# A change to a kernel

A Trainium2 kernel in raw Bass. Each change is traced through the code before it is run; then its result is given, and at the end why.

## The inputs

From the reference program:

~~~python
kernel_name = 'mk_prb_d1_jaxref_r8_f0dc4b'
~~~

The reference program's inputs, by name, type and shape:

~~~text
L0_attn_x: float32 [16, 256, 128]
L0_attn_in_proj_w: float32 [384, 128]
L0_attn_in_proj_b: float32 [384]
L0_attn_out_w: float32 [128, 128]
L0_attn_out_b: float32 [128]
L0_ffn_router_w: float32 [4, 128, 4]
L0_ffn_router_b: float32 [4, 4]
L0_ffn_ln_g: float32 [4, 4, 128]
L0_ffn_ln_b: float32 [4, 4, 128]
L0_ffn_w1: float32 [4, 4, 128, 512]
L0_ffn_b1: float32 [4, 4, 512]
L0_ffn_w2: float32 [4, 4, 512, 128]
L0_ffn_b2: float32 [4, 4, 128]
~~~

## The kernel

This version passes the check below. Parts that the changes do not touch are left out, as marked.

~~~python
import concourse.bass as bass
from concourse import mybir
from contextlib import ExitStack
def attention_and_experts_kernel(
    nc: bass.Bass,
    x_dram: bass.AP,
    in_proj_w: bass.AP,
    in_proj_b: bass.AP,
    out_w: bass.AP,
    out_b: bass.AP,
    router_w: bass.AP,
    router_b: bass.AP,
# ... lines 13 to 19 left out
):
# ... lines 21 to 26 left out
    B, S, D = x_dram.shape
    P = 128
    TB = S // P
    NT = B * TB
    L, E, _, F = w1_dram.shape
    FC = F // P
    GT = 4
    NG = NT // GT
    GN = GT * P
    EPS = 1e-5
# ... lines 37 to 39 left out
    SEL = TOP + 1
    CH = 4
    HC = NH // CH
    QC = HC * TOP
    SCALE = float(HD) ** -0.5
    HIGH = 0xFFFFF000
    K_TOP = 2
    LX = 2
    NX = LX * NG
    x_v = x_dram.rearrange("b (t p) h -> p (b t) h", p=P)
    out_v = out_dram.rearrange("b (t p) h -> p (b t) h", p=P)
    ctx = ExitStack()
    with ctx:
        def sb(name, shape, dt=fp32):
            return ctx.enter_context(nc.sbuf_tensor(name, shape, dt))
        def sem(name):
            return ctx.enter_context(nc.semaphore(name))
        x_in = sb("x_in", [P, NT, D])
        xn_all = sb("xn_all", [P, NT, D])
        state = sb("state", [P, NT, D])
        raw = sb("raw", [P, L * E * 2 * F])
        raw_v = raw[:].rearrange("p (l w e f) -> p l w e f", w=2, e=E, f=F)
        w1_raw = raw_v[:, :, 0]
        w2_raw = raw_v[:, :, 1]
        w1_hi = sb("w1_hi", [P, E, F], fp32r)
        w1_lo = sb("w1_lo", [P, E, F], fp32r)
        w1_gs = [sb(f"w1_g{i}", [P, F]) for i in range(2)]
        w2 = sb("w2", [P, E, FC, D])
        NB1 = L * E * FC
        COL_G, COL_B, COL_B1, COL_QKV = 0, L * E, 2 * L * E, 2 * L * E + NB1
# ... lines 70 to 76 stand in the diff
        rw_hi = sb("rw_hi", [P, LE1], fp32r)
        rw_lo = sb("rw_lo", [P, LE1], fp32r)
        rb = sb("rb", [P, LE1])
        rw_sum = sb("rw_sum", [P, LE1])
        b2 = sb("b2", [E, L + 1, D])
        proj = sb("proj", [P, 4, D])
# ... lines 83 to 88 stand in the diff
        slot = sb("slot", [P, SEL])
# ... lines 90 to 96 stand in the diff
        xT_lo = [sb(f"xT_lo{i}", [P, GN], fp32r) for i in range(2)]
        hid = [sb(f"hid{i}", [P, FC, GN]) for i in range(2)]
        stats = sb("stats", [P, GT, 6])
        mv = sb("mv", [P, GT, 2])
        ve = sb("ve", [P, GT])
        sd = sb("sd", [P, GT])
# ... lines 103 to 109 left out
        place = sb("place", [P, GT, E])
        chosen = sb("chosen", [P, GT, E])
        two = sb("two", [P, GT])
# ... lines 113 to 123 stand in the diff
        lane2 = sb("lane2", [P, GT, 2])
        mean = sb("mean", [P, GT])
        dev = sb("dev", [P, GT, D])
        q0 = sb("q0", [P, GT, D])
        q_hi = sb("q_hi", [P, GT, D])
# ... lines 129 to 133 left out
        var = sb("var", [P, GT])
        sqs = [sb(f"sqs{i}", [P, GT]) for i in range(7)]
        norm2 = sb("norm2", [P, GT])
# ... lines 137 to 142 left out
        root0 = sb("root0", [P, GT])
# ... lines 144 to 159 left out
        onehotT = [carve(S) for _ in range(2)]
# ... lines 161 to 164 left out
        mx = carve(CH)
# ... lines 166 to 171 left out
        ctxT = carve(SEL)
        res = carve(D)
        meanT = [carve(SEL) for _ in range(2)]
        bank = [ctx.enter_context(nc.psum_tensor(f"bank{i}", [P, GN], fp32)) for i in range(8)]
        h_ps = [bank[0], bank[1], bank[2], bank[0]]
        y_ps = bank[3:5]
        a_ps, t_ps, m_ps = bank[5], bank[6], bank[7]
        ld_x = [sem(f"ld_x{g}") for g in range(NG)]
        ld_rows = sem("ld_rows")
        ld_w1, ld_w2 = ([sem(f"ld_w{w}_{l}") for l in range(L)] for w in (1, 2))
        ld_proj, ld_small = sem("ld_proj"), sem("ld_small")
        pool_seq = sem("pool_seq")
        pool_const = sem("pool_const")
        pool_w2 = sem("pool_w2")
        pool_bias = sem("pool_bias")
        pool_alone = sem("pool_alone")
        pool_sd0 = sem("pool_sd0")
        pool_grp = sem("pool_grp")
        pool_sd = sem("pool_sd")
# ... lines 191 to 200 stand in the diff
        dve_xhat = sem("dve_xhat")
# ... lines 202 to 206 left out
        dve_y = sem("dve_y")
        dve_square = sem("dve_square")
        dve_xn = sem("dve_xn")
        pe_setup = sem("pe_setup")
        pe_b1 = sem("pe_b1")
# ... lines 212 to 215 left out
        pe_h = [sem(f"pe_h{f}") for f in range(FC)]
        pe_y = sem("pe_y")
        act_h = [sem(f"act_h{f}") for f in range(FC)]
        act_th = sem("act_th")
        act_seq = sem("act_seq")
        act_xn0 = sem("act_xn0")
# ... lines 222 to 225 left out
        act_kv = sem("act_kv")
        dve_onehot = sem("dve_onehot")
        pe_xq = sem("pe_xq")
# ... lines 229 to 239 left out
        dve_cx = sem("dve_cx")
# ... lines 241 to 244 left out
        dve_final = sem("dve_final")
        st_out = sem("st_out")
        class Own:
# ... lines 248 to 256 left out
            def wait(self, n=None):
                n = self.n if n is None else n
                if n > 0:
                    self.eng.wait_ge(self.s, n)
            def clear(self):
# ... lines 262 to 267 stand in the diff
            def load_x(g):
                sp.dma_start(x_in[:, g * GT:(g + 1) * GT, :],
                             x_v[:, g * GT:(g + 1) * GT, :]).then_inc(ld_x[g], 16)
            load_x(0)
            sp.dma_start(rows[COL_G:COL_B, :], ln_g.rearrange("l e h -> (l e) h")).then_inc(ld_rows, 16)
            sp.dma_start(rows[COL_B:COL_B1, :], ln_b.rearrange("l e h -> (l e) h")).then_inc(ld_rows, 16)
            sp.dma_start(rows[COL_B1:COL_QKV, :],
                         b1_dram.rearrange("l e (c p) -> (l e c) p", p=P)).then_inc(ld_rows, 16)
            sp.dma_start(rows[COL_QKV:NCOL, :],
# ... lines 277 to 292 stand in the diff
            act.dma_start(rw[:, 0:L * E], router_w.rearrange("l h e -> h l e")).then_inc(ld_small, 16)
            act.dma_start(rb[:, 0:L * E],
# ... lines 295 to 318 stand in the diff
            def keep_xbT(b2_):
                act.wait_ge(pe_row, b2_)
                nc.scalar.copy(xbT[:], t_ps[:, S:2 * S]).then_inc(act_xbT, 1)
            def keep_kv(b2_, s):
                act.wait_ge(pe_kv, b2_)
                nc.scalar.activation(kT[s][:], t_ps[:, 0:S], ACT.Identity,
                                     bias=cols[:, COL_QKV + 1:COL_QKV + 2])
                nc.scalar.copy(v[s][:].rearrange("p t h -> p (t h)"), t_ps[:, S:2 * S]).then_inc(act_kv, 1)
            def keep_res(b1):
                act.wait_ge(pe_res, b1)
                nc.scalar.copy(res[0:SEL, :], a_ps[0:SEL, 0:D]).then_inc(act_res, 1)
            def exponentials(b1):
                act.wait_ge(dve_mx, b1)
                for c in range(CH):
                    ins = nc.scalar.activation(
                        prob[0:QC, c, :], (a_ps, m_ps)[c // 2][0:QC, (c % 2) * S:(c % 2 + 1) * S], ACT.Exp,
                        bias=nmx[0:QC, c:c + 1], scale=SCALE, accum_out=den[0:QC, c:c + 1])
                ins.then_inc(act_exp, 1)
# ... lines 337 to 354 stand in the diff
                            act.wait_ge(pe_y, c[e])
                        act.wait_ge(pe_h[f], c[e])
                        nc.scalar.activation(
                            hid[e % 2][:, f, :], h_ps[f][:], ACT.Gelu,
                            bias=bias_l[:, e * FC + f:e * FC + f + 1],
                        ).then_inc(act_h[f], 1)
                    if attend and e == 0:
                        keep_xbT(b2_)
                        keep_res(b1)
                    if attend and e == 1:
# ... lines 365 to 383 stand in the diff
            own = Own(pool, pool_seq)
            def select(t, compare, fill, base, pattern, mult):
                return own(nc.gpsimd.affine_select(out=t, in_=t, compare_op=compare, fill=fill, base=base,
# ... lines 387 to 392 stand in the diff
            own(nc.gpsimd.memset(mean_col[:], 1.0 / S))
            own(nc.gpsimd.memset(top_row[:], 1.0))
            own(nc.gpsimd.memset(half[:], 0.5))
            own(nc.gpsimd.memset(rw[:, L * E:], 0.0))
            own(nc.gpsimd.memset(rb[:, L * E:], 0.0))
            own(nc.gpsimd.memset(b2[:, L, :], 0.0))
            own(nc.gpsimd.iota(slot[:], pattern=[[1, SEL]], base=0, channel_multiplier=0,
# ... lines 400 to 405 stand in the diff
            own(nc.gpsimd.memset(top_row[:, TOP:SEL], 0.0))
            own.wait()
# ... lines 408 to 419 stand in the diff
                nc.gpsimd.tensor_copy(xn_all[:, bass.ds(tile, GT), :], xn[:]).then_inc(pool_xn, 1)
            def take(tile, s):
# ... lines 422 to 434 stand in the diff
                nc.gpsimd.tensor_copy(state[:, bass.ds(tile, GT), :], grp[s][:]).then_inc(pool_store, 1)
            def bring(row, s):
                nc.gpsimd.tensor_copy(xb[s][:], xn_all[:, bass.ds(row * TB, TB), :])
# ... lines 438 to 505 stand in the diff
            own = Own(dve, dve_seq)
            def wide(t, n, m=D):
                return t.unsqueeze(2).to_broadcast([P, n, m])
            def exact_variance(tile):
                xg = x_in[:, bass.ds(tile, GT), :]
# ... lines 511 to 570 left out
            def exact_remainder():
                last = [None] * GT
# ... lines 573 to 580 left out
            def exact_quotient(g1):
# ... lines 582 to 586 left out
                dve.wait_ge(dve_xn, g1)
                k = own(V.tensor_tensor(rem[:], xn[:], xn[:], ALU.mult))
                own.wait(k)
                k = own(V.tensor_reduce(win[:], rem[:].rearrange("p t (w k) -> p t w k", w=4), X, ALU.add))
                own.wait(k)
                own(V.tensor_reduce(norm2[:], win[:], X, ALU.add), dve_square)
            def exact_norm(count, tile):
                dve.wait_ge(pool_root, count)
# ... lines 595 to 602 stand in the diff
                own(V.tensor_tensor(w1_lo[:, e], w1_g[:], w1_hi[:, e].bitcast(fp32), ALU.subtract), dve_w1)
            def group_stats(s, n2):
                dve.wait_ge(pool_grp, n2)
# ... lines 606 to 612 left out
            def normalise(s, n1, n2):
                dve.wait_ge(pool_sd, n2)
                own(V.reciprocal(rsd[:], sd[:]))
                own.wait()
                if n1 is not None:
                    dve.wait_ge(pe_xT, n1)
                for t in range(GT):
                    ins = V.tensor_scalar(xhat[:, t], grp[s][:, t], mv[:, t, 0:1], rsd[:, t:t + 1],
                                          ALU.subtract, ALU.mult)
                    own(ins, dve_xhat) if t == GT - 1 else own(ins)
            def split_xT(s, n2):
                dve.wait_ge(pe_xT, n2)
                own(V.tensor_copy(xT_hi[s][:], t_ps[:]))
                own.wait()
                own(V.tensor_tensor(xT_lo[s][:], t_ps[:], xT_hi[s][:].bitcast(fp32), ALU.subtract), dve_xT)
            def rank_experts(s, n2, col):
# ... lines 629 to 693 left out
            def keep_xq(b2_, s):
                dve.wait_ge(pe_xq, b2_)
                own(V.tensor_copy(xqT[:], t_ps[:, 0:SEL]))
                own(V.tensor_copy(meanT[s][:, TOP:SEL], t_ps[:, SEL:SEL + 1]))
                own(V.tensor_copy(onehotT[s][0:SEL, :], t_ps[0:SEL, P:P + S]), dve_xq)
            def spread_q(b2_, s):
                dve.wait_ge(pe_q, b2_)
                own(V.tensor_scalar(qT[:, 0:TOP], t_ps[:, 0:TOP], cols[:, COL_QKV:COL_QKV + 1], None, ALU.add))
                own.wait()
                own(V.tensor_tensor(qbd[s][:], qT[:, 0:TOP].unsqueeze(1).to_broadcast([P, NH, TOP]),
                                    heads[:], ALU.mult), dve_qbd)
# ... lines 705 to 721 left out
            def pick_heads(b1):
# ... lines 723 to 728 left out
                own(V.tensor_scalar(ctxT[:, 0:TOP], cx[:], cols[:, COL_QKV + 2:COL_QKV + 3], None,
                                    ALU.add), dve_cx)
            def add_attention(b1, tile):
                dve.wait_ge(pe_out, b1)
# ... lines 733 to 804 stand in the diff
                    maxima(b1)
                elif s == 0:
                    exact_root(n1)
# ... lines 808 to 863 stand in the diff
            pe.wait_ge(pool_const, 1)
            pe.wait_ge(ld_rows, 64)
            T.transpose(t_ps[:, 0:NCOL], rows[0:NCOL, :], ident[0:NCOL, 0:NCOL]).then_inc(pe_setup, 1)
            pe.wait_ge(ld_small, 64)
            T.matmul(y_ps[0][:, 0:LE1], ones[:], rw[:], start=True, stop=True).then_inc(pe_setup, 1)
            pe.wait_ge(dve_setup, 1)
            def transpose_x(n2, n1, b2_=None):
                pe.wait_ge(dve_xhat, n2)
                if n1 is not None:
                    pe.wait_ge(dve_xT, n1)
                if b2_ is not None:
                    pe.wait_ge(act_kv, b2_)
# ... lines 876 to 878 left out
            def route(s, n2, n1, col, b1=None):
# ... lines 880 to 891 left out
            def transpose_comb(s, n2):
                pe.wait_ge(dve_comb, n2)
                for t in range(GT):
                    ins = T.transpose(m_ps[0:E, t * P:(t + 1) * P], comb[s][:, t], ident[:])
                ins.then_inc(pe_combT, 1)
            def second_bias(n1, l):
                pe.wait_ge(pool_const, 1)
# ... lines 899 to 905 stand in the diff
                for f in range(FC):
                    if f == 0:
                        pe.wait_ge(act_h[FC - 1], c)
                    elif f == FC - 1:
                        pe.wait_ge(act_h[0], c1)
                    else:
                        pe.wait_ge(act_h[f], c)
# ... lines 913 to 915 left out
                    T.matmul(h_ps[f][:], lo, xT_hi[s][:], start=False, stop=True).then_inc(pe_h[f], 1)
            def outputs(e, c1, c2, w):
                pe.wait_ge(dve_y, c1)
                pe.wait_ge(pool_w2, w)
# ... lines 920 to 926 left out
            def row_first(b2_, s):
                pe.wait_ge(pool_row, b2_)
                for a in range(TB):
                    T.transpose(t_ps[:, a * P:(a + 1) * P], eb[s][:, a], ident[:])
                for a in range(TB):
                    ins = T.transpose(t_ps[:, S + a * P:S + (a + 1) * P], xb[s][:, a], ident[:])
                ins.then_inc(pe_row, 1)
            def row_kv(b2_):
                pe.wait_ge(act_xbT, b2_)
                pe.wait_ge(dve_onehot, b2_)
                T.matmul(t_ps[:, 0:S], projT[:, 1], xbT[:], start=True, stop=True)
                for a in range(TB):
                    ins = T.matmul(t_ps[:, S + a * D:S + (a + 1) * D], xbT[:, a * P:(a + 1) * P],
                                   projT[:, 2], start=True, stop=True)
                ins.then_inc(pe_kv, 1)
            def row_select(s):
                for a in range(TB):
                    T.transpose(t_ps[0:SEL, (1 + a) * P:(2 + a) * P], onehot[:, a], ident[:])
                for a in range(TB):
                    T.matmul(t_ps[:, 0:SEL], xb[s][:, a], onehot[:, a], start=(a == 0), stop=(a == TB - 1))
                for a in range(TB):
                    ins = T.matmul(t_ps[:, SEL:SEL + 1], xb[s][:, a], mean_col[:], start=(a == 0), stop=(a == TB - 1))
                ins.then_inc(pe_xq, 1)
            def row_q(b2_):
                pe.wait_ge(dve_xq, b2_)
                T.matmul(t_ps[:, 0:SEL], projT[:, 0], xqT[:], start=True, stop=True).then_inc(pe_q, 1)
# ... lines 953 to 959 left out
            def transpose_prob(b1):
                pe.wait_ge(dve_prob, b1)
                for a, ps in enumerate((a_ps, m_ps)):
                    for c in range(CH):
                        ins = T.transpose(ps[:, c * QC:(c + 1) * QC], prob[0:QC, c, a * P:(a + 1) * P],
                                          ident[0:QC, 0:QC])
                ins.then_inc(pe_pT, 1)
            def contexts(b1, s):
# ... lines 968 to 970 left out
                T.matmul(a_ps[:, 0:NH * TOP], v[s][:, 1], pT[:, 1], start=False, stop=True).then_inc(pe_cx, 1)
            def results(b1, s):
                T.matmul(a_ps[0:SEL, 0:D], meanT[s][:], ident[:], start=True, stop=False)
                T.matmul(a_ps[0:SEL, 0:D], top_row[:], ob[:], start=False, stop=False)
                T.matmul(a_ps[0:SEL, 0:D], ctxT[:], projT[:, 3], start=False, stop=True).then_inc(pe_res, 1)
            def spread_results(b1, s):
                pe.wait_ge(act_res, b1)
                for a in range(TB):
# ... lines 979 to 996 stand in the diff
                    pe.wait_ge(dve_qbd, b1)
                    row_first(b2_, 1 - s)
                    pe.wait_ge(dve_cx, b1)
# ... lines 1000 to 1005 left out
                if attend:
                    pe.wait_ge(dve_out, b1)
                    pe.wait_ge(dve_z, n1)
                    row_scores(s)
                    row_kv(b2_)
                hidden(s, 2, c[3], c[4], w[2])
                outputs(1, c[2], c[3], w[1])
# ... lines 1013 to 1055 stand in the diff
_INS = ["L0_attn_x", "L0_attn_in_proj_w", "L0_attn_in_proj_b", "L0_attn_out_w", "L0_attn_out_b",
        "L0_ffn_router_w", "L0_ffn_router_b", "L0_ffn_ln_g", "L0_ffn_ln_b", "L0_ffn_w1", "L0_ffn_b1",
# ... lines 1058 to 1074 left out
~~~

## The check

Each version is built for the chip and then run in the instruction-level simulator with its race detector on. The run must end, and the outputs must be finite and agree with the reference within bounds. A version can fail by a data race, a semaphore race, a deadlock, NaN or inf, wrong values, a read of memory that it has not written, or a refusal by the build. The simulator fills memory that was never written with NaN and refuses most reads of bytes that still belong to an earlier tile. The race detector takes semaphore waits and drains, with what follows from them, as order. Queue order serves between TensorE's matmuls and transposes, except in the row-tile case below; on another engine it does not order a compute instruction's write after an earlier compute instruction's read, whatever the distance. It also counts as data races, when nothing orders them, two engines on one PSUM bank and 32-partition quadrant, reads included; two matmuls from different row tiles of one tiling mode into one bank and quadrant; and two Pool instructions in which different Q7 cores both read or both write the same 16 partitions, the cores being counted from each operand's start partition. A wait on an engine's compute instruction covers its earlier compute instructions. Most reads of SBUF or PSUM bytes last written under another tensor's name are refused, padding included.

## Change 1, to the kernel above

~~~diff
--- before.py
+++ after.py
@@ -70,7 +70,9 @@
         NCOL = COL_QKV + 3
         rows = sb("rows", [P, P])
         cols = sb("cols", [P, NCOL])
-        bias1 = sb("bias1", [P, NB1])
+        ln_b_diag = sb("ln_b_diag", [P, L * E, L * E])
+        bias_rows = sb("bias_rows", [L * E, F])
+        bias1 = sb("bias1", [P, L * E, FC])
         bias_l = sb("bias_l", [P, E * FC])
         LE1 = (L + 1) * E
         rw = sb("rw", [P, LE1])
@@ -83,6 +85,7 @@
         projT = sb("projT", [P, 4, D])
         ob = sb("ob", [1, D])
         ident = sb("ident", [P, P])
+        eye = sb("eye", [P, L * E, L * E])
         ones = sb("ones", [P, P])
         before4 = sb("before4", [P, E, E])
         before = sb("before", [P, TB, S])
@@ -90,7 +93,7 @@
         heads = sb("heads", [P, NH, TOP])
         mean_col = sb("mean_col", [P, 1])
         top_row = sb("top_row", [1, SEL])
-        half = sb("half", [P, NT])
+        half = sb("half", [P, GT])
         grp = [sb(f"grp{i}", [P, GT, D]) for i in range(2)]
         xhat = sb("xhat", [P, GT, D])
         xT_hi = [sb(f"xT_hi{i}", [P, GN], fp32r) for i in range(2)]
@@ -113,11 +116,12 @@
         comb = [sb(f"comb{i}", [P, GT, E]) for i in range(2)]
         combT = sb("combT", [E, GN])
         stats0 = sb("stats0", [P, GT, 6])
-        mv0 = sb("mv0", [P, NT, 2])
-        ve0 = sb("ve0", [P, NT])
-        sd0 = sb("sd0", [P, NT])
-        rsd0 = sb("rsd0", [P, NT])
-        nmean0 = sb("nmean0", [P, NT])
+        mv0 = sb("mv0", [P, GT, 2])
+        ve0 = sb("ve0", [P, GT])
+        sd0 = sb("sd0", [P, GT])
+        rsd0 = sb("rsd0", [P, GT])
+        nmean0 = sb("nmean0", [P, GT])
+        x_dev = sb("x_dev", [P, GT, D])
         lane = sb("lane", [P, GT, 16])
         lane8 = sb("lane8", [P, GT, 2, 4])
         lane4 = sb("lane4", [P, GT, 4])
@@ -191,10 +195,13 @@
         pool_root = sem("pool_root")
         pool_xn = sem("pool_xn")
         pool_store = sem("pool_store")
+        pool_out = sem("pool_out")
         dve_seq = sem("dve_seq")
         dve_setup = sem("dve_setup")
         dve_var0 = sem("dve_var0")
         dve_rsd0 = sem("dve_rsd0")
+        dve_diag = sem("dve_diag")
+        dve_brow = sem("dve_brow")
         dve_b1 = sem("dve_b1")
         dve_w1 = sem("dve_w1")
         dve_var = sem("dve_var")
@@ -262,6 +269,11 @@
                 self.wait()
                 self.eng.sem_clear(self.s)
                 self.n = 0
+        def load_w2(eng, l):
+            eng.dma_start(w2_raw[:, l].rearrange("p e (c h) -> p e c h", h=D),
+                          w2_dram[l].rearrange("e (c p) h -> p e c h", p=P)).then_inc(ld_w2[l], 16)
+        def snap(eng, x):
+            return x if isinstance(x, int) else eng.snap(x)
         block = ctx.enter_context(nc.Block())
         @block.sync
         def _(sp):
@@ -277,16 +289,24 @@
                          in_proj_b.rearrange("(c p) -> c p", p=P)).then_inc(ld_rows, 16)
             def load_w1(l):
                 sp.dma_start(w1_raw[:, l], w1_dram[l].rearrange("e p f -> p e f")).then_inc(ld_w1[l], 16)
+            load_x(1)
             load_w1(0)
-            for g in range(1, NG):
+            for g in range(2, NG):
                 load_x(g)
+            sp.dma_start(proj[:, 0:3, :], in_proj_w.rearrange("(c p) h -> p c h", p=P)).then_inc(ld_proj, 16)
+            sp.dma_start(proj[:, 3, :], out_w).then_inc(ld_proj, 16)
             for l in range(1, L):
                 load_w1(l)
-            for g in range(NG):
-                sp.wait_ge(dve_final, g + 1)
-                sp.dma_start(out_v[:, g * GT:(g + 1) * GT, :],
-                             x_in[:, g * GT:(g + 1) * GT, :]).then_inc(st_out, 16)
-            sp.wait_ge(st_out, 16 * NG)
+            for l in range(1, L):
+                load_w2(sp, l)
+            with sp.Fori(0, NG - 1) as g:
+                sp.wait_ge(pool_out, sp.snap(g + 2))
+                sp.dma_start(out_v[:, bass.ds(g * GT, GT), :], x_in[:, bass.ds(g * GT, GT), :]).then_inc(st_out, 16)
+            for t in range(GT):
+                tile = (NG - 1) * GT + t
+                sp.wait_ge(dve_final, t + 1)
+                sp.dma_start(out_v[:, tile, :], x_in[:, tile, :]).then_inc(st_out, 16)
+            sp.wait_ge(st_out, 16 * (NG - 1 + GT))
         @block.scalar
         def _(act):
             own = Own(act, act_seq)
@@ -295,24 +315,19 @@
                           router_b.rearrange("l e -> (l e)").partition_broadcast(P)).then_inc(ld_small, 16)
             act.dma_start(b2[:, 0:L, :], b2_dram.rearrange("l e h -> e l h")).then_inc(ld_small, 16)
             act.dma_start(ob[:], out_b.unsqueeze(0)).then_inc(ld_small, 16)
-            def load_w2(l):
-                act.dma_start(w2_raw[:, l].rearrange("p e (c h) -> p e c h", h=D),
-                              w2_dram[l].rearrange("e (c p) h -> p e c h", p=P)).then_inc(ld_w2[l], 16)
-            load_w2(0)
-            act.dma_start(proj[:, 0:3, :], in_proj_w.rearrange("(c p) h -> p c h", p=P)).then_inc(ld_proj, 16)
-            act.dma_start(proj[:, 3, :], out_w).then_inc(ld_proj, 16)
-            for l in range(1, L):
-                load_w2(l)
+            load_w2(act, 0)
             for f in range(FC):
                 act.sem_inc(act_h[f], 1)
-            def first_norm(g):
-                tiles = range(g * GT, (g + 1) * GT)
-                for t in tiles:
-                    own(nc.scalar.activation(state[:, t], x_in[:, t], ACT.Identity, bias=nmean0[:, t:t + 1]))
-                own.wait()
-                for t in tiles:
-                    ins = nc.scalar.activation(state[:, t], state[:, t], ACT.Identity, scale=rsd0[:, t:t + 1])
-                    own(ins, act_xn0) if t == tiles[-1] else own(ins)
+            def first_norm(g1, tile):
+                act.wait_ge(dve_rsd0, g1)
+                xs = x_in[:, bass.ds(tile, GT), :]
+                for t in range(GT):
+                    own(nc.scalar.activation(x_dev[:, t], xs[:, t], ACT.Identity, bias=nmean0[:, t:t + 1]))
+                own.wait()
+                for t in range(GT):
+                    ins = nc.scalar.activation(state[:, bass.ds(tile, GT), :][:, t], x_dev[:, t], ACT.Identity,
+                                               scale=rsd0[:, t:t + 1])
+                    own(ins, act_xn0) if t == GT - 1 else own(ins)
             def weigh(n2):
                 act.wait_ge(dve_arg, n2)
                 nc.scalar.activation(th[:], arg[:], ACT.Tanh).then_inc(act_th, 1)
@@ -337,18 +352,13 @@
             def keep_pT(b1):
                 act.wait_ge(pe_pT, b1)
                 nc.scalar.copy(pT[:, 1, :], m_ps[:, 0:NH * TOP]).then_inc(act_pT, 1)
-            def layers(first, last, attend):
-                with act.Fori(first, last) as l:
-                    act.wait_ge(pool_bias, nc.scalar.snap(l + 1))
-                    with act.Fori(0, NG // 2) as i:
-                        for s in range(2):
-                            step(l, i, s, attend)
-            def step(l, i, s, attend):
+            def step(l, i, s, last):
                 n = l * NG + i * 2 + s
-                c = [nc.scalar.snap(n * E + k) for k in range(1, E + 1)]
-                n2 = nc.scalar.snap(n + 2)
-                if attend:
-                    b1, b2_ = nc.scalar.snap(n - (NX - 1)), nc.scalar.snap(n - (NX - 2))
+                attend = l >= LX
+                c = [snap(act, n * E + k) for k in range(1, E + 1)]
+                n2 = snap(act, n + 2)
+                if attend:
+                    b1, b2_ = snap(act, n - (NX - 1)), snap(act, n - (NX - 2))
                 for e in range(E):
                     for f in range(FC):
                         if f == 0:
@@ -365,19 +375,27 @@
                         keep_kv(b2_, 1 - s)
                     if attend and e == 2:
                         exponentials(b1)
+                    if l == 0 and not last and e == 1:
+                        first_norm(snap(act, n + 3), snap(act, n * GT + 2 * GT))
                 if attend:
                     keep_pT(b1)
                 weigh(n2)
-            act.wait_ge(dve_rsd0, 1)
-            first_norm(0)
+            first_norm(1, 0)
             weigh(1)
-            act.wait_ge(dve_rsd0, 2)
-            for g in range(1, NG):
-                first_norm(g)
-            layers(0, LX, False)
-            keep_xbT(1)
-            keep_kv(1, 0)
-            layers(LX, L, True)
+            first_norm(2, GT)
+            for l in range(L):
+                act.wait_ge(pool_bias, l + 1)
+                own.clear()
+                with act.Fori(0, NG // 2 - 1) as i:
+                    for s in range(2):
+                        step(l, i, s, last=False)
+                        if l == 0:
+                            own.clear()
+                for s in range(2):
+                    step(l, NG // 2 - 1, s, last=True)
+                    if l == LX - 1 and s == 1:
+                        keep_xbT(1)
+                        keep_kv(1, 0)
             keep_res(B + 1)
         @block.gpsimd
         def _(pool):
@@ -387,6 +405,7 @@
                                                    pattern=pattern, channel_multiplier=mult))
             own(nc.gpsimd.memset(ident[:], 0.0))
             own(nc.gpsimd.memset(ones[:], 1.0))
+            own(nc.gpsimd.memset(eye[:], 1.0))
             own(nc.gpsimd.memset(before4[:], 0.0))
             own(nc.gpsimd.memset(before[:], 0.0))
             own(nc.gpsimd.memset(heads[:], 1.0))
@@ -400,6 +419,7 @@
                                allow_small_or_imprecise_dtypes=True))
             own.wait()
             select(ident[:], ALU.not_equal, 1.0, 0, [[-1, P]], 1)
+            select(eye[:], ALU.is_equal, 0.0, 0, [[1, L * E], [-1, L * E]], 0)
             select(before4[:], ALU.is_ge, 1.0, 0, [[-1, E], [1, E]], 0)
             select(before[:], ALU.is_ge, 1.0, 0, [[-P, TB], [1, S]], -1)
             select(heads[:], ALU.is_ge, 0.0, 0, [[-HD, NH], [0, TOP]], 1)
@@ -408,12 +428,12 @@
             select(heads[:], ALU.is_ge, 0.0, HD - 1, [[HD, NH], [0, TOP]], -1)
             own.wait()
             pool.sem_inc(pool_const, 1)
-            def first_sd(g0, g1):
-                cols_ = slice(g0 * GT, g1 * GT)
-                nc.gpsimd.tensor_tensor(sd0[:, cols_], ve0[:, cols_], half[:, cols_], ALU.pow).then_inc(pool_sd0, 1)
+            def first_sd(g1):
+                pool.wait_ge(dve_var0, g1)
+                nc.gpsimd.tensor_tensor(sd0[:], ve0[:], half[:], ALU.pow).then_inc(pool_sd0, 1)
             def exact_root(square, count):
                 pool.wait_ge(dve_square, count)
-                nc.gpsimd.tensor_tensor(root0[:], square[:], half[:, 0:GT], ALU.pow).then_inc(pool_root, 1)
+                nc.gpsimd.tensor_tensor(root0[:], square[:], half[:], ALU.pow).then_inc(pool_root, 1)
             def keep_xn(g1, tile):
                 pool.wait_ge(dve_setup, 1)
                 pool.wait_ge(dve_xn, g1)
@@ -422,13 +442,22 @@
                 nc.gpsimd.tensor_copy(grp[s][:], state[:, bass.ds(tile, GT), :]).then_inc(pool_grp, 1)
             def deviation(n2):
                 pool.wait_ge(dve_var, n2)
-                nc.gpsimd.tensor_tensor(sd[:], ve[:], half[:, 0:GT], ALU.pow).then_inc(pool_sd, 1)
+                nc.gpsimd.tensor_tensor(sd[:], ve[:], half[:], ALU.pow).then_inc(pool_sd, 1)
             def place_w2(l, e):
-                nc.gpsimd.tensor_copy(w2[:, e].rearrange("p c h -> p (c h)"),
-                                      w2_raw[:, bass.ds(l, 1), e].rearrange("p o f -> p (o f)")
-                                      ).then_inc(pool_w2, 1)
+                if l > 0:
+                    pool.wait_ge(pe_y, (l * NG - 1) * E + e + 3)
+                pool.wait_ge(ld_w2[l], 16)
+                nc.gpsimd.tensor_copy(w2[:, e].rearrange("p c h -> p (c h)"), w2_raw[:, l, e]).then_inc(pool_w2, 1)
             def place_bias(l):
-                nc.gpsimd.tensor_copy(bias_l[:], bias1[:, bass.ds(l * (E * FC), E * FC)]).then_inc(pool_bias, 1)
+                pool.wait_ge(act_h[FC - 1], l * NG * E + 1)
+                pool.wait_ge(dve_b1, 1 if l == 0 else 2)
+                nc.gpsimd.tensor_copy(bias_l[:], bias1[:, l * E:(l + 1) * E].rearrange("p e c -> p (e c)")
+                                      ).then_inc(pool_bias, 1)
+            def output(c6, tile, s):
+                pool.wait_ge(dve_y, c6)
+                pool.sem_inc(pool_alone, 1)
+                xs = x_in[:, bass.ds(tile, GT), :]
+                nc.gpsimd.tensor_tensor(xs, xs, grp[s][:], ALU.add).then_inc(pool_out, 1)
             def store(c6, tile, s):
                 pool.wait_ge(dve_y, c6)
                 pool.sem_inc(pool_alone, 1)
@@ -438,68 +467,64 @@
                 nc.gpsimd.tensor_copy(ecol[s][:], norm[:, bass.ds(row * TB, TB)])
                 nc.gpsimd.tensor_copy(
                     eb[s][:], norm[:, bass.ds(row * TB, TB)].unsqueeze(2).to_broadcast([P, TB, P])).then_inc(pool_row, 1)
-            def step(l, i, s, attend):
+            def step(l, i, s, last):
                 n = l * NG + i * 2 + s
-                n1 = nc.gpsimd.snap(n + 1)
-                n2 = nc.gpsimd.snap(n + 2)
-                c6 = nc.gpsimd.snap(n * E + (E + 2))
+                n1, n2 = snap(pool, n + 1), snap(pool, n + 2)
+                c6 = snap(pool, n * E + (E + 2))
+                end = last and s == 1
                 pool.wait_ge(dve_setup, 1)
-                pool.wait_ge(pool_store, n1)
-                take(nc.gpsimd.snap(((i * 2 + (s + 1)) % NG) * GT), 1 - s)
+                pool.wait_ge(pool_store, snap(pool, n + 1) if l < L - 1 else NG * (L - 1) + 1)
+                if l == L - 1:
+                    pool.wait_ge(dve_setup, 1)
+                    pool.wait_ge(pool_out, snap(pool, i * 2 + (s + 1)))
+                if l == 0 and not last:
+                    pool.wait_ge(act_xn0, n2)
+                take(snap(pool, ((i * 2 + (s + 1)) % NG) * GT), 1 - s)
                 deviation(n2)
-                if attend:
-                    row = nc.gpsimd.snap((n - (NX - 2)) % B)
+                if l == 0 and not last:
+                    first_sd(snap(pool, n + 3))
+                if l >= LX:
                     pool.wait_ge(dve_setup, 1)
-                    pool.wait_ge(pe_xq, nc.gpsimd.snap(n - (NX - 1)))
-                    bring(row, s)
+                    pool.wait_ge(pe_xq, snap(pool, n - (NX - 1)))
+                    bring(snap(pool, (n - (NX - 2)) % B), s)
+                elif s == 0:
+                    exact_root(var, n1)
                 else:
-                    g1 = nc.gpsimd.snap(l * (NG // 2) + (i + 1))
-                    if s == 0:
-                        exact_root(var, nc.gpsimd.snap(l * NG + (i * 2 + 1)))
-                    else:
-                        keep_xn(g1, nc.gpsimd.snap(l * (NG // 2 * GT) + i * GT))
-                        exact_root(norm2, n1)
-                store(c6, nc.gpsimd.snap((i * 2 + s) * GT), s)
-            def place_layer(l):
-                pool.wait_ge(dve_setup, 1)
-                pool.wait_ge(act_h[FC - 1], nc.gpsimd.snap(l * (NG * E) + 1))
-                pool.wait_ge(dve_b1, 2)
-                place_bias(l)
-                for e in range(E):
-                    pool.wait_ge(dve_setup, 1)
-                    pool.wait_ge(pe_y, nc.gpsimd.snap(l * (NG * E) + (e - E + 3)))
-                    place_w2(l, e)
-            def layers(first, last, attend):
-                with pool.Fori(first, last) as l:
-                    if first > 0:
-                        place_layer(l)
-                    with pool.Fori(0, NG // 2) as i:
-                        for s in range(2):
-                            step(l, i, s, attend)
-            pool.wait_ge(dve_var0, 1)
-            first_sd(0, 1)
+                    keep_xn(snap(pool, l * (NG // 2) + (i + 1)), snap(pool, l * (NG // 2 * GT) + i * GT))
+                    exact_root(norm2, n1)
+                if end and l < L - 1:
+                    for e in range(E - 1):
+                        place_w2(l + 1, e)
+                if l < L - 1:
+                    store(c6, snap(pool, (i * 2 + s) * GT), s)
+                elif not end:
+                    output(c6, snap(pool, (i * 2 + s) * GT), s)
+                if end and l < L - 1:
+                    place_bias(l + 1)
+                    place_w2(l + 1, E - 1)
+            first_sd(1)
             pool.wait_ge(act_xn0, 1)
             take(0, 0)
             deviation(1)
-            pool.wait_ge(dve_var0, 2)
-            first_sd(1, NG)
-            pool.wait_ge(ld_w2[0], 16)
+            first_sd(2)
             for e in range(E):
                 place_w2(0, e)
-            pool.wait_ge(dve_b1, 1)
             place_bias(0)
             pool.sem_inc(pool_store, 1)
-            pool.wait_ge(act_xn0, NG)
-            layers(0, 1, False)
-            for l in range(1, L):
-                pool.wait_ge(ld_w2[l], 16)
-            layers(1, LX, False)
-            pool.wait_ge(pool_w2, LX * E)
-            pool.wait_ge(pool_xn, NG)
-            pool.wait_ge(dve_cx, 1)
-            for s in range(2):
-                bring(s, s)
-            layers(LX, L, True)
+            for l in range(L):
+                if l == L - 1:
+                    pool.sem_inc(pool_out, 1)
+                if l == LX:
+                    pool.wait_ge(pool_w2, LX * E)
+                    pool.wait_ge(pool_xn, NG)
+                    pool.wait_ge(dve_cx, 1)
+                    for s in range(2):
+                        bring(s, s)
+                with pool.Fori(0, NG // 2 - 1) as i:
+                    for s in range(2):
+                        step(l, i, s, last=False)
+                for s in range(2):
+                    step(l, NG // 2 - 1, s, last=True)
         @block.vector
         def _(dve):
             V = nc.vector
@@ -595,8 +620,8 @@
                 exact_sqrt(norm[:, bass.ds(tile, GT)], norm2[:], root0[:], [t[:] for t in sqs])
             def place_w1(l, e):
                 w1_g = w1_gs[e % 2]
-                own(V.tensor_scalar(w1_g[:], w1_raw[:, bass.ds(l, 1), e].rearrange("p o f -> p (o f)"),
-                                    cols[:, bass.ds(l * E + (COL_G + e), 1)], None, ALU.mult))
+                own(V.tensor_scalar(w1_g[:], w1_raw[:, l, e], cols[:, COL_G + l * E + e:COL_G + l * E + e + 1],
+                                    None, ALU.mult))
                 own.wait()
                 own(V.tensor_copy(w1_hi[:, e], w1_g[:]))
                 own.wait()
@@ -733,72 +758,78 @@
                 own(V.tensor_tensor(x_in[:, bass.ds(tile, TB), :],
                                     a_ps[:, 0:TB * D].rearrange("p (t h) -> p t h", h=D),
                                     x_in[:, bass.ds(tile, TB), :], ALU.add), dve_out)
-            def first_stats(g):
-                dve.wait_ge(ld_x[g], 16)
-                own.wait()
-                for t in range(GT):
-                    own(V.bn_stats(stats0[:, t], x_in[:, g * GT + t]))
-                own.wait()
-                for t in range(GT):
-                    own(V.bn_aggr(mv0[:, g * GT + t], stats0[:, t]))
-            def first_variance(g0, g1):
-                own.wait()
-                own(V.tensor_scalar(ve0[:, g0 * GT:g1 * GT], mv0[:, g0 * GT:g1 * GT, 1], EPS, None, ALU.add),
-                    dve_var0)
-            def first_deviation(g0, g1):
-                own(V.tensor_scalar(nmean0[:, g0 * GT:g1 * GT], mv0[:, g0 * GT:g1 * GT, 0], -1.0, None, ALU.mult))
-                own.wait()
-                own(V.reciprocal(rsd0[:, g0 * GT:g1 * GT], sd0[:, g0 * GT:g1 * GT]), dve_rsd0)
-            first_stats(0)
-            first_variance(0, 1)
+            def first_variance(g1, tile):
+                xs = x_in[:, bass.ds(tile, GT), :]
+                for t in range(GT):
+                    own(V.bn_stats(stats0[:, t], xs[:, t]))
+                own.wait()
+                for t in range(GT):
+                    own(V.bn_aggr(mv0[:, t], stats0[:, t]))
+                own.wait()
+                own(V.tensor_scalar(ve0[:], mv0[:, :, 1], EPS, None, ALU.add), dve_var0)
+            def first_deviation(g1):
+                own(V.tensor_scalar(nmean0[:], mv0[:, :, 0], -1.0, None, ALU.mult))
+                own.wait()
+                dve.wait_ge(pool_sd0, g1)
+                own(V.reciprocal(rsd0[:], sd0[:]), dve_rsd0)
+            def first_biases(m0, m1, count):
+                dve.wait_ge(pe_b1, count)
+                own(V.tensor_copy(bias_rows[0:m1, :], a_ps[0:m1, :]), dve_brow)
+                dve.wait_ge(pe_b1, count + 1)
+                own(V.tensor_tensor(bias1[:, m0:m1], a_ps[:, 0:FC * m1].rearrange("p (c m) -> p m c", m=m1)[:, m0:m1],
+                                    cols[:, COL_B1 + m0 * FC:COL_B1 + m1 * FC].rearrange("p (m c) -> p m c", c=FC),
+                                    ALU.add), dve_b1)
+            dve.wait_ge(ld_x[0], 16)
+            first_variance(1, 0)
             dve.wait_ge(pe_setup, 1)
             own(V.tensor_copy(cols[:], t_ps[:, 0:NCOL]))
-            dve.wait_ge(pool_sd0, 1)
-            first_deviation(0, 1)
+            first_deviation(1)
             dve.wait_ge(pe_setup, 2)
             own(V.tensor_copy(rw_sum[:], y_ps[0][:, 0:LE1]))
             own(V.tensor_copy(rw_hi[:], rw[:]))
             own.wait()
+            own(V.tensor_tensor(ln_b_diag[:], cols[:, COL_B:COL_B1].unsqueeze(2).to_broadcast([P, L * E, L * E]),
+                                eye[:], ALU.mult), dve_diag)
             own(V.tensor_tensor(rw_lo[:], rw[:], rw_hi[:].bitcast(fp32), ALU.subtract), dve_setup)
+            dve.wait_ge(ld_x[1], 16)
+            first_variance(2, GT)
             group_stats(0, 1)
+            first_deviation(2)
+            normalise(0, None, 1)
             dve.wait_ge(ld_w1[0], 16)
             place_w1(0, 0)
-            normalise(0, None, 1)
-            for g in range(1, NG):
-                first_stats(g)
-                if g == 2:
-                    split_xT(0, 1)
-            first_variance(1, NG)
+            split_xT(0, 1)
+            place_w1(0, 1)
             rank_experts(0, 1, 0)
-            place_w1(0, 1)
+            first_biases(0, E, 1)
             combine(0, 1)
-            dve.wait_ge(pool_sd0, 2)
-            first_deviation(1, NG)
-            dve.wait_ge(pe_b1, 1)
-            own(V.tensor_tensor(bias1[:, 0:E * FC], a_ps[:, 0:E * FC], cols[:, COL_B1:COL_B1 + E * FC], ALU.add),
-                dve_b1)
             for e in range(2, E):
                 place_w1(0, e)
-            dve.wait_ge(pe_setup, 3)
-            own(V.tensor_copy(projT[:].rearrange("p c h -> p (c h)"), a_ps[:]))
-            own.wait()
+            for g in range(2, NG):
+                dve.wait_ge(ld_x[g], 16)
             dve.sem_inc(dve_y, 2)
-            def step(l, i, s, attend):
+            def step(l, i, s, last):
                 n = l * NG + i * 2 + s
-                c = {k: V.snap(n * E + k) for k in range(3, E + 3)}
-                n1, n2 = V.snap(n + 1), V.snap(n + 2)
-                g_tile = l * (NG // 2 * GT) + i * GT
-                if attend:
-                    b1, b2_ = V.snap(n - (NX - 1)), V.snap(n - (NX - 2))
+                c = {k: snap(V, n * E + k) for k in range(3, E + 3)}
+                n1, n2 = snap(V, n + 1), snap(V, n + 2)
+                g_tile = snap(V, l * (NG // 2 * GT) + i * GT)
+                attend = l >= LX
+                place = last and s == 1 and l < L - 1
+                if l == 0 and not last:
+                    first_variance(None, snap(V, n * GT + 2 * GT))
+                if attend:
+                    b1, b2_ = snap(V, n - (NX - 1)), snap(V, n - (NX - 2))
                 keep_combT(n1)
                 if attend:
                     rank_tokens(b2_, 1 - s)
                 add_z(s, n1)
                 if attend:
-                    add_attention(b1, V.snap(((n - (NX - B + 1)) % B) * TB))
+                    add_attention(b1, snap(V, ((n - (NX - B + 1)) % B) * TB))
+                if l == 0 and not last:
+                    first_deviation(snap(V, n + 3))
                 group_stats(1 - s, n2)
                 if not attend and s == 0:
-                    exact_variance(V.snap(g_tile))
+                    exact_variance(g_tile)
                 add_y(s, 0, c[3])
                 normalise(1 - s, n1, n2)
                 if attend:
@@ -808,56 +839,60 @@
                 else:
                     exact_remainder()
                 add_y(s, 1, c[4])
+                if place:
+                    place_w1(l + 1, 0)
                 split_xT(1 - s, n2)
                 if attend:
                     probabilities(b1)
                 elif s == 1:
-                    exact_quotient(V.snap(l * (NG // 2) + (i + 1)))
-                if attend:
+                    exact_quotient(snap(V, l * (NG // 2) + (i + 1)))
+                if attend:
+                    keep_xq(b2_, 1 - s)
                     keep_pT(b1)
-                    keep_xq(b2_, 1 - s)
                 add_y(s, 2, c[5])
-                rank_experts(1 - s, n2, V.snap(((n + 1) // NG) * E))
+                if place:
+                    place_w1(l + 1, 1)
+                rank_experts(1 - s, n2, snap(V, ((n + 1) // NG) * E))
                 if attend:
                     spread_q(b2_, 1 - s)
                     pick_heads(b1)
                 combine(1 - s, n2)
                 if not attend and s == 1:
-                    exact_norm(n1, V.snap(g_tile))
+                    exact_norm(n1, g_tile)
                 add_y(s, 3, c[6])
+                if place:
+                    for e in range(2, E):
+                        place_w1(l + 1, e)
                 own.clear()
-            def layers(first, last, attend):
-                own.clear()
-                with dve.Fori(first, last) as l:
-                    if first > 0:
-                        for e in range(E):
-                            place_w1(l, e)
-                        own.clear()
-                    with dve.Fori(0, NG // 2) as i:
-                        for s in range(2):
-                            step(l, i, s, attend)
-            layers(0, 1, False)
-            dve.wait_ge(pe_b1, 2)
-            own(V.tensor_tensor(bias1[:, E * FC:], a_ps[:, 0:NB1 - E * FC], cols[:, COL_B1 + E * FC:COL_QKV],
-                                ALU.add), dve_b1)
-            for l in range(1, L):
-                dve.wait_ge(ld_w1[l], 16)
-            layers(1, LX, False)
-            dve.wait_ge(pool_w2, LX * E)
-            for t in (onehotT[1], meanT[0], meanT[1], mx):
-                own(V.memset(t[:], 0.0))
-            own(V.memset(ctxT[:], 0.0), dve_cx)
-            dve.wait_ge(dve_cx, 1)
-            rank_tokens(1, 0)
-            keep_xq(1, 0)
-            spread_q(1, 0)
-            layers(LX, L, True)
+            own.clear()
+            for l in range(L):
+                if l == LX:
+                    dve.wait_ge(pool_w2, LX * E)
+                    for t in (onehotT[1], meanT[0], meanT[1], mx):
+                        own(V.memset(t[:], 0.0))
+                    own(V.memset(ctxT[:], 0.0), dve_cx)
+                    dve.wait_ge(dve_cx, 1)
+                    rank_tokens(1, 0)
+                    keep_xq(1, 0)
+                    spread_q(1, 0)
+                    own.clear()
+                with dve.Fori(0, NG // 2 - 1) as i:
+                    for s in range(2):
+                        step(l, i, s, last=False)
+                if l == 0:
+                    first_biases(E, L * E, 3)
+                if l == 1:
+                    dve.wait_ge(pe_setup, 3)
+                    own(V.tensor_copy(projT[:].rearrange("p c h -> p (c h)"), a_ps[:]))
+                for s in range(2):
+                    if l < L - 1:
+                        dve.wait_ge(ld_w1[l + 1], 16)
+                    step(l, NG // 2 - 1, s, last=True)
             add_attention(B + 1, (B - 1) * TB)
             dve.wait_ge(dve_out, B + 1)
-            dve.wait_ge(pool_store, NX * L // LX + 1)
-            for g in range(NG):
-                own(V.tensor_tensor(x_in[:, g * GT:(g + 1) * GT, :], x_in[:, g * GT:(g + 1) * GT, :],
-                                    state[:, g * GT:(g + 1) * GT, :], ALU.add), dve_final)
+            for t in range(GT):
+                tile = (NG - 1) * GT + t
+                own(V.tensor_tensor(x_in[:, tile, :], x_in[:, tile, :], grp[1][:, t], ALU.add), dve_final)
         @block.tensor
         def _(pe):
             T = nc.tensor
@@ -899,7 +934,7 @@
                 pe.wait_ge(dve_combT, n1)
                 for t in range(GT):
                     ins = T.matmul(m_ps[:, t * D:(t + 1) * D], combT[:, t * P:(t + 1) * P],
-                                   b2[:, bass.ds(l, 1), :].rearrange("e o h -> e (o h)"), start=True, stop=True)
+                                   b2[:, l, :], start=True, stop=True)
                 ins.then_inc(pe_z, 1)
             def hidden(s, e, c, c1, w):
                 pe.wait_ge(dve_w1, w)
@@ -979,18 +1014,24 @@
                     ins = T.matmul(a_ps[:, a * D:(a + 1) * D], onehotT[s][0:SEL, a * P:(a + 1) * P],
                                    res[0:SEL, :], start=True, stop=True)
                 ins.then_inc(pe_out, 1)
-            def first_biases(ms):
-                for j, m in enumerate(ms):
-                    for f in range(FC):
-                        ins = T.matmul(a_ps[:, j * FC + f:j * FC + f + 1], w1_raw[:, m // E, m % E, f * P:(f + 1) * P],
-                                       cols[:, COL_B + m:COL_B + m + 1], start=True, stop=True)
+            def first_biases(m0, m1, count):
+                for m in range(m0, m1):
+                    ins = T.matmul(a_ps[0:m1, :], ln_b_diag[:, m, 0:m1], w1_raw[:, m // E, m % E],
+                                   start=(m == m0), stop=(m == m1 - 1))
                 ins.then_inc(pe_b1, 1)
-            def step(l, i, s, w, attend):
+                pe.wait_ge(dve_brow, count)
+                for f in range(FC):
+                    ins = T.transpose(a_ps[:, f * m1:(f + 1) * m1], bias_rows[0:m1, f * P:(f + 1) * P],
+                                      ident[0:m1, 0:m1])
+                ins.then_inc(pe_b1, 1)
+            def step(l, i, s):
                 n = l * NG + i * 2 + s
-                c = {k: T.snap(n * E + k) for k in range(1, E + 2)}
-                n1, n2 = T.snap(n + 1), T.snap(n + 2)
-                if attend:
-                    b1, b2_ = T.snap(n - (NX - 1)), T.snap(n - (NX - 2))
+                attend = l >= LX
+                w = [l * E + (e + 1) for e in range(E)]
+                c = {k: snap(T, n * E + k) for k in range(1, E + 2)}
+                n1, n2 = snap(T, n + 1), snap(T, n + 2)
+                if attend:
+                    b1, b2_ = snap(T, n - (NX - 1)), snap(T, n - (NX - 2))
                 hidden(s, 0, c[1], c[2], w[0])
                 transpose_comb(s, n1)
                 if attend:
@@ -1013,43 +1054,44 @@
                 transpose_x(n2, n1, b2_ if attend else None)
                 hidden(s, 3, c[4], c[5], w[3])
                 if attend:
-                    transpose_prob(b1)
                     pe.wait_ge(dve_xT, n2)
                     row_select(1 - s)
+                    transpose_prob(b1)
                 outputs(2, c[3], c[4], w[2])
-                route(1 - s, n2, n1, T.snap(((n + 1) // NG) * E), b1 if attend else None)
+                route(1 - s, n2, n1, snap(T, ((n + 1) // NG) * E), b1 if attend else None)
                 if attend:
                     row_q(b2_)
                     contexts(b1, s)
                 outputs(3, c[4], c[5], w[3])
-            def layers(first, last, attend):
-                with pe.Fori(first, last) as l:
-                    w = [T.snap(l * E + (e + 1)) for e in range(E)]
-                    with pe.Fori(0, NG // 2) as i:
-                        for s in range(2):
-                            step(l, i, s, w, attend)
             transpose_x(1, None)
             pe.wait_ge(ld_w1[0], 16)
-            first_biases(range(E))
+            pe.wait_ge(dve_diag, 1)
             route(0, 1, None, 0)
-            pe.wait_ge(ld_proj, 32)
-            pe.wait_ge(dve_b1, 1)
-            for c in range(4):
-                ins = T.transpose(a_ps[:, c * D:(c + 1) * D], proj[:, c, :], ident[:])
-            ins.then_inc(pe_setup, 1)
+            first_biases(0, E, 1)
             pe.sem_inc(pe_y, 2)
-            pe.wait_ge(dve_w1, E)
-            layers(0, 1, False)
-            for l in range(1, L):
-                pe.wait_ge(ld_w1[l], 16)
-            first_biases(range(E, L * E))
-            layers(1, LX, False)
-            row_first(1, 0)
-            row_kv(1)
-            pe.wait_ge(act_kv, 1)
-            row_select(0)
-            row_q(1)
-            layers(LX, L, True)
+            for l in range(L):
+                if l == LX:
+                    row_first(1, 0)
+                    row_kv(1)
+                    pe.wait_ge(act_kv, 1)
+                    row_select(0)
+                    row_q(1)
+                with pe.Fori(0, NG // 2 - 1) as i:
+                    for s in range(2):
+                        step(l, i, s)
+                if l == 0:
+                    for m in range(1, L):
+                        pe.wait_ge(ld_w1[m], 16)
+                    pe.wait_ge(dve_b1, 1)
+                    first_biases(E, L * E, 2)
+                for s in range(2):
+                    step(l, NG // 2 - 1, s)
+                if l == 0:
+                    pe.wait_ge(ld_proj, 32)
+                    pe.wait_ge(dve_b1, 2)
+                    for c in range(4):
+                        ins = T.transpose(a_ps[:, c * D:(c + 1) * D], proj[:, c, :], ident[:])
+                    ins.then_inc(pe_setup, 1)
             pe.wait_ge(dve_cx, B + 1)
             results(B + 1, 1)
             spread_results(B + 1, 1)
~~~

### Trace

1. The hunks, in order.
- Buffers: `ln_b_diag`, `bias_rows`, `eye` and `x_dev` are new. `bias1` becomes [P, L*E, FC]. `half`, `mv0`, `ve0`, `sd0`, `rsd0` and `nmean0` shrink to GT columns.
- Semaphores: `pool_out`, `dve_diag` and `dve_brow` are new.
- Helpers: `load_w2(eng, l)` and `snap(eng, x)`.
- SP: load order changes, `proj` and the later `w2` loads move here, and stores follow `pool_out` and then per-tile `dve_final`.
- ACT: `first_norm(g1, tile)` goes through `x_dev`, and later groups are normalised inside layer 0's steps.
- Pool: `eye` is set up, `first_sd(g1)` runs per group, placement moves to layer ends, and `output` is new.
- DVE: `first_variance` and `first_deviation` run per group inside layer 0. Biases go through `bias_rows`, and `place_w1` moves into the last step.
- PE: `first_biases` uses `a_ps` rows and transposes, and the layers are Python loops.

2. Sizes. `h_ps` has four entries, so FC = 4 and F = 512; the code uses E = 4. The attention counts end at `B + 1`, and with TB = 2, NG = B/2, so L - LX = 2 and L = 4. NG = NT // GT is 8, since L0_attn_x is [16, 256, 128]. Layer 0 must have at least one loop trip for its streamed groups to exist. `for g in range(2, NG)` together with loads 0 and 1 covers every group.

3. `eye`: pattern `[[1, 16], [-1, 16]]` with `is_equal` keeps 1.0 where m = m' and fills 0 elsewhere. The memset precedes `own.wait()`. DVE's read needs `pool_const`. PE waits `pool_const` before its `pe_setup` increments, and DVE waits `pe_setup` 2 before `ln_b_diag`. That read is ordered.

4. Biases. PE `first_biases(0, E, 1)` writes `a_ps[0:4, :]`, taking `pe_b1` to 1, and then waits `dve_brow` 1. DVE waits `pe_b1` 1, copies and raises `dve_brow`. PE transposes, taking `pe_b1` to 2, and DVE waits 2. The second call is 3 and 4 with `dve_brow` 2, preceded by `pe.wait_ge(dve_b1, 1)`. Row m of the product receives only diagonal m. In the second call rows 0 to 3 are zero and are not used. The counts agree.

5. Prologue of the first normalisation. DVE `first_variance(1, 0)` raises `dve_var0` to 1. Pool `first_sd(1)` raises `pool_sd0` to 1. DVE `first_deviation(1)` raises `dve_rsd0` to 1. ACT `first_norm(1, 0)` raises `act_xn0` to 1. Pool runs `take(0, 0)`, then `deviation(1)`, which waits `dve_var` 1.
DVE then runs `first_variance(2, GT)`, `group_stats(0, 1)` and `first_deviation(2)`. Since `group_stats` precedes `first_deviation`, Pool passes `deviation(1)` and reaches `first_sd(2)`, so `pool_sd0` becomes 2. The prologue advances.

6. Is `x_dev` overwritten by `first_norm(2, GT)` while the first call still reads it? ACT first waits `dve_rsd0` 2. That increment follows DVE's `group_stats(0, 1)`, which waits `pool_grp` 1. That in turn follows Pool's wait on `act_xn0` 1, the last scale read. The chain closes it. The same chain protects `nmean0` from `first_deviation(2)`.

7. Is `nmean0` safe in step 0, where DVE writes it before waiting on `pool_sd0`? Before it comes `keep_combT(1)`. PE's `transpose_comb` follows `hidden(s, 0, c[1], c[2], w[0])`, which at f = 3 waits `act_h[0]` ≥ 2. That is ACT's first Gelu of step 0, after `first_norm(2, GT)` in ACT's stream, and a wait on an engine's compute instruction covers its earlier compute instructions. The access is ordered.

8. Now the semaphores of step 0, layer 0: n = 0, n2 = 2, n + 3 = 3. Pool's stream is `pool.wait_ge(act_xn0, n2)`, `take(...)`, `deviation(n2)`, then `first_sd(snap(pool, n + 3))`.
`deviation(2)` begins `pool.wait_ge(dve_var, n2)`, so Pool stops there until `dve_var` reaches 2. Only after that can `first_sd(3)` raise `pool_sd0` from 2 to 3.

9. DVE's stream for the same step is `first_variance(None, ...)`, `keep_combT(n1)`, `add_z(s, n1)`, `first_deviation(snap(V, n + 3))`, then `group_stats(1 - s, n2)`. `first_deviation` contains `dve.wait_ge(pool_sd0, g1)` with g1 = 3. So DVE does not reach `group_stats(1, 2)` until `pool_sd0` is 3.

10. Could `dve_var` reach 2 without that `group_stats`? The incrementing line is among the omitted lines of `group_stats`. The prologue needs `dve_var` 1 with only `group_stats(0, 1)` to supply it. Step n asks for n + 2, which fits one increment per call. `first_variance` signals `dve_var0`, a different semaphore. `ve`, which Pool reads after this wait, holds the statistics of `grp`, and those for `grp[1]` cannot exist before `group_stats(1, 2)`.

11. Could `pool_sd0` reach 3 otherwise? Its only increment is in `first_sd`. The calls before the loop are `first_sd(1)` and `first_sd(2)`. The third is the one behind `deviation(2)`. The cycle is therefore: DVE waits for `pool_sd0` 3, Pool waits for `dve_var` 2, and DVE's increment stands behind its own wait. Each engine has its own instruction stream, so neither later instruction can pass the blocked wait.

12. Do the engines get this far? Pool's `place_bias(0)` needs `act_h[3]` ≥ 1, given by `act.sem_inc`, and `dve_b1` 1, given in the DVE prologue. `pool_store` is raised to 1, so Pool's wait on it in step 0 passes. `act_xn0` 2 comes from `first_norm(2, GT)`. DVE has had `ld_x` for all groups. Both reach the cycle.

13. Remaining places. ACT's `own.clear()` in layer 0 first waits for its own count. SP's `pool_out` wait of g + 2 matches the initial increment of 1 plus one per `output`. `a_ps` for `projT` waits `dve_b1` 2. New SBUF is a few KiB per partition, and the total cannot be formed from the printed lines. None of these is met before step 0 of layer 0.

14. Weighing. No printed prologue access was found unordered. The cycle between `first_deviation(n + 3)` placed before `group_stats` on DVE and `first_sd` placed after `deviation` on Pool holds on every schedule at the first trip. The forecast is a deadlock in step 0 of layer 0. The residual doubt is the omitted body of `group_stats`.

Verdict before the run: it deadlocks (chance of passing: 4 in 100).

### Result

The version deadlocked.

~~~text
DeadlockException: Deadlock detected!
simulate(): machine quiescent with 13 timeline(s) still parked — deadlock:
  Core 0: DVE waits for PL, PL waits for DVE.
  The program has branches, so an instruction said to be still to come may never run.
  Core 0: DVE is stuck at I-1909 (Reciprocal, kernel.py:774): pool_sd0 (Sem124) is 2 and must be >= 3. PL I-1206 (TensorTensor, kernel.py:433) would add 1, but comes 2 instructions after I-1202, where PL is stuck; 1 more instruction would add to it.
  Core 0: PL is stuck at I-1202 (TensorTensor, kernel.py:445): dve_var (Sem139) is 1 and must be >= 2. DVE I-1923 (TensorScalarPtr, kernel.py:637) would add 1, but comes 10 instructions after I-1909, where DVE is stuck; 15 more instructions would add to it.
  Core 0: PE is stuck at I-4512 (Matmult, kernel.py:949): act_h0 (Sem160) is 3 and must be >= 4. ACT I-154 (Activation, kernel.py:367) adds 1 on each pass of its loop, and ACT is stuck in that loop at I-8034; 63 more instructions would add t
~~~

## Trying a fix

Steps 8 to 11 found this fault: DVE stands in `first_deviation` with `pool_sd0` at 2 of 3, Pool in `deviation` with `dve_var` at 1 of 2. The repair must let `first_sd(n + 3)` run before Pool waits for `group_stats`; swapping Pool's two calls keeps DVE's order.

~~~diff
--- before.py
+++ after.py
@@ -481,7 +481,7 @@
                     pool.wait_ge(act_xn0, n2)
                 take(snap(pool, ((i * 2 + (s + 1)) % NG) * GT), 1 - s)
-                deviation(n2)
                 if l == 0 and not last:
                     first_sd(snap(pool, n + 3))
+                deviation(n2)
                 if l >= LX:
                     pool.wait_ge(dve_setup, 1)
~~~

`first_sd(n + 3)` needs only `dve_var0` n + 3, which DVE raises at the start of step n, so `pool_sd0` advances and `group_stats` follows. That same wait covers DVE's last reads of `sd0`, so overwriting it stays ordered. No semaphore count or buffer changes. The risk is a second fault that the deadlock hid in the streamed normalisation, the layer-end placement or the final stores, partly in left-out lines. Chance of passing: 80 in 100.

The patched version passed the check.

The run confirms that `first_sd(n + 3)` ahead of `deviation(n2)` breaks the cycle, and that no second fault showed in the check; the patched version was not run on a chip. The patch cures the fault and adds no wait: DVE raises `dve_var0` for this step before `dve_var`. It gives up no part of the change; `deviation` merely stands behind `first_sd` in Pool's stream. No other printed place shows the same slip. The "must" written before the run is too strong: `first_deviation` moved behind `group_stats` on DVE would also break this cycle, since Pool's `deviation` would then pass and reach `first_sd`.

## Why change 1 failed

The deciding rule comes from the code: a wait cannot be met when every increment that could still meet it stands behind another engine's wait, and every increment that could still meet that wait stands behind the first one, each in an in-order stream.

The kernel before the change ran `first_sd(1, NG)` and `first_deviation(1, NG)` before the layers, so no such pair stood in the loop. A chip would hang too (not run): the Trainium skill's page on debugging hangs names unsatisfiable semaphore waits as a cause.

The trace in hindsight. The forecast was right, and by the real cause; steps 8 to 11 decided it. One side remark is false: step 13 says that none of its places is met before step 0 of layer 0, but ACT's `own.clear()` also stands before the loop of layer 0, and the SBUF total is settled at the build. The forecast does not rest on it.

Step 10 inferred from the counts that `group_stats` raises `dve_var`, since its body is left out. The message places that increment after DVE's blocked wait, which agrees, and the patched version, which frees that wait, passes. Step 7 rested partly on the unprinted body of `keep_combT`; the failing run stopped too early to test later trips, and the patched version ran through them with no race reported. The trace named no second fault, and the patched version showed none.

To carry over. When work that hands values between engines is moved in their streams, as from one-off setup into a loop step, write the engines' waits and increments in stream order for the first trip and for any later trip that differs, and check that the waits close no cycle. One wait may stand before an increment that another engine needs, as DVE's wait for `pool_sd0` still stands before its increment of `dve_var` in the passing version; the fault needs the increment it waits for to stand, directly or through further engines, behind the wait for that increment.
